# A change to a kernel

A Trainium2 kernel in raw Bass. Each change is traced through the code before it is run; then its result is given, and at the end why.

## The reference

~~~python
import numpy as np
import jax
import jax.numpy as jnp
def _softmax(x, axis=-1):
    return jax.nn.softmax(x, axis=axis)
def _gelu(x):
    return jax.nn.gelu(x, approximate=True)
def _silu(x):
    return jax.nn.silu(x)
def _sigmoid(x):
    return jax.nn.sigmoid(x)
def _layernorm(x, axis=-1, eps=1e-05):
    m = jnp.mean(x, axis=axis, keepdims=True)
    v = jnp.var(x, axis=axis, keepdims=True)
    return (x - m) / jnp.sqrt(v + eps)
def _scatter_add(tgt, idx, src, axis=0):
    return tgt.at[idx].add(src)
def _segment_sum(src, seg, n):
    return jax.ops.segment_sum(src, seg, n)
kernel_name = 'mk_sandwich_d1_jaxref_r4_2ba063'
def setup_inputs(seed: int=0):
    np.random.seed(seed)
    _w = jnp.asarray
    def _L0_attn_setup():
        import jax, jax.numpy as jnp
        import numpy as np
        N_HEAD = 16
        PAGE_SIZE = 64
        ROPE_THETA = 10000.0
        def _rope_tables(T, D, dtype):
            inv = 1.0 / ROPE_THETA ** (np.arange(0, D, 2, dtype=np.float32) / D)
            ang = np.outer(np.arange(T, dtype=np.float32), inv)
            return (jnp.asarray(np.cos(ang), dtype), jnp.asarray(np.sin(ang), dtype))
        def _apply_rope(x, cos, sin):
            x1 = x[..., 0::2]
            x2 = x[..., 1::2]
            c = cos[None, :, None, :]
            s = sin[None, :, None, :]
            out = jnp.stack([x1 * c - x2 * s, x1 * s + x2 * c], axis=-1)
            return out.reshape(x.shape)
        key = jax.random.key(seed)
        ks = jax.random.split(key, 6)
        B, T, E = (2, 512, 256)
        L = E // 2
        sc = lambda fan: 1.0 / np.sqrt(fan)
        return {'x': jax.random.normal(ks[0], (B, T, E), jnp.float32), 'wq': jax.random.normal(ks[1], (E, E), jnp.float32) * sc(E), 'w_down': jax.random.normal(ks[2], (E, L), jnp.float32) * sc(E), 'wk_up': jax.random.normal(ks[3], (L, E), jnp.float32) * sc(L), 'wv_up': jax.random.normal(ks[4], (L, E), jnp.float32) * sc(L), 'wo': jax.random.normal(ks[5], (E, E), jnp.float32) * sc(E)}
    _L0_attn_in = _L0_attn_setup()
    def _L0_ffn_setup():
        import jax, jax.numpy as jnp
        import numpy as np
        D_IN, D_HID = (256, 1024)
        def _ternary(key, shape):
            return jax.random.randint(key, shape, -1, 2).astype(jnp.float32)
        def _tlin(x, w, s):
            return jnp.einsum('bsi,oi->bso', x, w) * s
        key = jax.random.key(seed)
        ks = jax.random.split(key, 12)
        inv = lambda fan: 1.0 / np.sqrt(fan).astype(np.float32)
        return {'x': jax.random.normal(ks[0], (4, 512, D_IN), dtype=jnp.float32), 'w1_w': _ternary(ks[1], (D_HID, D_IN)), 'w1_s': jax.random.uniform(ks[2], (D_HID,), dtype=jnp.float32) * inv(D_IN), 'w2_w': _ternary(ks[3], (D_HID, D_IN)), 'w2_s': jax.random.uniform(ks[4], (D_HID,), dtype=jnp.float32) * inv(D_IN), 'h1_w': _ternary(ks[5], (D_HID, D_HID)), 'h1_s': jax.random.uniform(ks[6], (D_HID,), dtype=jnp.float32) * inv(D_HID), 'h2_w': _ternary(ks[7], (D_HID, D_HID)), 'h2_s': jax.random.uniform(ks[8], (D_HID,), dtype=jnp.float32) * inv(D_HID), 'w3_w': _ternary(ks[9], (D_IN, D_HID)), 'w3_s': jax.random.uniform(ks[10], (D_IN,), dtype=jnp.float32) * inv(D_HID)}
    _L0_ffn_in = _L0_ffn_setup()
    _d = {'L0_attn_x': _L0_attn_in['x'], 'L0_attn_wq': _L0_attn_in['wq'], 'L0_attn_w_down': _L0_attn_in['w_down'], 'L0_attn_wk_up': _L0_attn_in['wk_up'], 'L0_attn_wv_up': _L0_attn_in['wv_up'], 'L0_attn_wo': _L0_attn_in['wo'], 'L0_ffn_w1_w': _L0_ffn_in['w1_w'], 'L0_ffn_w1_s': _L0_ffn_in['w1_s'], 'L0_ffn_w2_w': _L0_ffn_in['w2_w'], 'L0_ffn_w2_s': _L0_ffn_in['w2_s'], 'L0_ffn_h1_w': _L0_ffn_in['h1_w'], 'L0_ffn_h1_s': _L0_ffn_in['h1_s'], 'L0_ffn_h2_w': _L0_ffn_in['h2_w'], 'L0_ffn_h2_s': _L0_ffn_in['h2_s'], 'L0_ffn_w3_w': _L0_ffn_in['w3_w'], 'L0_ffn_w3_s': _L0_ffn_in['w3_s']}
    _x0 = _d['L0_attn_x']
    _d['L0_attn_x'] = jax.random.normal(jax.random.fold_in(jax.random.key(seed), 1), (16, 512, 256), dtype=_x0.dtype)
    del _x0
    return _d
def reference(L0_attn_x, L0_attn_wq, L0_attn_w_down, L0_attn_wk_up, L0_attn_wv_up, L0_attn_wo, L0_ffn_w1_w, L0_ffn_w1_s, L0_ffn_w2_w, L0_ffn_w2_s, L0_ffn_h1_w, L0_ffn_h1_s, L0_ffn_h2_w, L0_ffn_h2_s, L0_ffn_w3_w, L0_ffn_w3_s):
    def _L0_attn_ref(x, wq, w_down, wk_up, wv_up, wo):
        import jax, jax.numpy as jnp
        import numpy as np
        N_HEAD = 16
        PAGE_SIZE = 64
        ROPE_THETA = 10000.0
        def _rope_tables(T, D, dtype):
            inv = 1.0 / ROPE_THETA ** (np.arange(0, D, 2, dtype=np.float32) / D)
            ang = np.outer(np.arange(T, dtype=np.float32), inv)
            return (jnp.asarray(np.cos(ang), dtype), jnp.asarray(np.sin(ang), dtype))
        def _apply_rope(x, cos, sin):
            x1 = x[..., 0::2]
            x2 = x[..., 1::2]
            c = cos[None, :, None, :]
            s = sin[None, :, None, :]
            out = jnp.stack([x1 * c - x2 * s, x1 * s + x2 * c], axis=-1)
            return out.reshape(x.shape)
        B, T, E = x.shape
        H = N_HEAD
        D = E // H
        q = (x @ wq).reshape(B, T, H, D)
        lat = x @ w_down
        k = (lat @ wk_up).reshape(B, T, H, D)
        v = (lat @ wv_up).reshape(B, T, H, D)
        cos, sin = _rope_tables(T, D, x.dtype)
        q = _apply_rope(q, cos, sin)
        k = _apply_rope(k, cos, sin)
        scale = 1.0 / jnp.sqrt(jnp.asarray(D, x.dtype))
        scores = jnp.einsum('bqhd,bkhd->bhqk', q, k) * scale
        pages = jnp.arange(T) // PAGE_SIZE
        allowed = pages[None, :] <= pages[:, None]
        scores = jnp.where(allowed[None, None], scores, jnp.finfo(scores.dtype).min)
        attn = jax.nn.softmax(scores, axis=-1)
        out = jnp.einsum('bhqk,bkhd->bqhd', attn, v).reshape(B, T, E)
        return out @ wo
    def _L0_ffn_ref(x, w1_w, w1_s, w2_w, w2_s, h1_w, h1_s, h2_w, h2_s, w3_w, w3_s):
        import jax, jax.numpy as jnp
        import numpy as np
        D_IN, D_HID = (256, 1024)
        def _ternary(key, shape):
            return jax.random.randint(key, shape, -1, 2).astype(jnp.float32)
        def _tlin(x, w, s):
            return jnp.einsum('bsi,oi->bso', x, w) * s
        h = jax.nn.silu(_tlin(x, w1_w, w1_s)) * _tlin(x, w2_w, w2_s)
        h = jax.nn.gelu(_tlin(h, h1_w, h1_s), approximate=False)
        h = jax.nn.gelu(_tlin(h, h2_w, h2_s), approximate=False)
        return _tlin(h, w3_w, w3_s)
    x = L0_attn_x
    x = x + _layernorm(_L0_attn_ref(_layernorm(x, axis=-1), L0_attn_wq, L0_attn_w_down, L0_attn_wk_up, L0_attn_wv_up, L0_attn_wo), axis=-1)
    x = x + _layernorm(_L0_ffn_ref(_layernorm(x, axis=-1), L0_ffn_w1_w, L0_ffn_w1_s, L0_ffn_w2_w, L0_ffn_w2_s, L0_ffn_h1_w, L0_ffn_h1_s, L0_ffn_h2_w, L0_ffn_h2_s, L0_ffn_w3_w, L0_ffn_w3_s), axis=-1)
    return x
_drawn_inputs = setup_inputs
def setup_inputs(seed=0):
    import zlib
    import numpy as np
    out = dict(_drawn_inputs(seed))
    spreads = {}
    factors = {}
    for name, (base, spread) in spreads.items():
        noise = np.random.default_rng([zlib.crc32(name.encode()), seed]).standard_normal(out[name].shape)
        drawn = base * np.exp(spread * noise) if base else spread * noise
        out[name] = jnp.asarray(drawn.astype(out[name].dtype))
    for name, factor in factors.items():
        out[name] = (out[name] * factor).astype(out[name].dtype)
    return out
~~~

## The kernel

This version passes the check below. Parts that the changes do not touch are left out, as marked.

~~~python
from contextlib import ExitStack
import numpy as np
import concourse.bass as bass
from concourse import mybir
F32 = mybir.dt.float32
BF16 = mybir.dt.bfloat16
ALU = mybir.AluOpType
ACT = mybir.ActivationFunctionType
AX = mybir.AxisListType
P = 128
B, T, E = 16, 512, 256
L = E // 2
H, D = 16, 16
F = 1024
PAGE = 64
TT = T // P
KE = E // P
KF = F // P
HG = 4
NG = H // HG
VW = D + 1
COL = 32
EPS = 1e-5
SCALE = float(D) ** -0.5
MASKED = -1e30
ROWS_QK = 7 * D
ROW_MASK = ROWS_QK
ROW_MAX = ROW_MASK + TT
Q_STACK = ((0, 0, 1), (0, 1, 1), (0, 2, 1), (1, 3, 1), (1, 4, 1), (1, 5, 1), (2, 6, 1))
K_STACK = ((0, 0, 3), (0, 3, 3), (0, 6, 1))
STACKS = 16 * (len(Q_STACK) + len(K_STACK))
WEIGHT_LOADS = 11
LN = TT + 7
STEPS = NG * TT
def program(nc, x, wq, wd, wk, wv, wo, w1, s1, w2, s2, h1, sh1, h2, sh2, w3, s3,
            cos, sin, qconst, kconst, ident, identb, out):
    scratch = nc.dram_tensor("qk_parts", [2, 3, 2, P, T], BF16).ap()
    max_scratch = nc.dram_tensor("max_parts", [3 * H, T], BF16).ap()
    with ExitStack() as ctx:
        def sb(name, shape, dt=F32):
            return ctx.enter_context(nc.sbuf_tensor(name, shape, dt))
        def sem(name):
            return ctx.enter_context(nc.semaphore(name))
        w1_sb, w2_sb = sb("w1_sb", [P, KE, F]), sb("w2_sb", [P, KE, F])
        h1_sb, h2_sb = sb("h1_sb", [P, KF, F]), sb("h2_sb", [P, KF, F])
        w3_sb = sb("w3_sb", [P, KF, E])
# ... lines 47 to 50 left out
        s_sb = sb("s_sb", [P, 4, KF])
        s3_sb = sb("s3_sb", [P, E])
# ... lines 53 to 61 left out
        on = sb("on", [P, TT, E])
        x1n, x1o = sb("x1n", [P, TT, E]), sb("x1o", [P, TT, E])
        turned = sb("turned", [P, KE, T])
        hid_a, hid_b = sb("hid_a", [P, KF, T]), sb("hid_b", [P, KF, T])
        probs = hid_b[:, :, :].rearrange("p (s h) t -> p s h t", s=2)
        tmp = sb("tmp", [P, 2, T])
        xt = hid_a[:, 0:TT * E // T, :].rearrange("p a (b e) -> p (a b) e", e=E)
        og = rot[:, 1, 1, :]
        mt = parts[0:3 * H, 0, 0, :]
        xnT = rot[:, 0, :, :]
        latT = rot[:, 1, 0, :]
        stage = tmp[:, :, :].rearrange("p a (b e) -> p (a b) e", e=E)
        st = [sb(f"st{n}", [P, TT, 6]) for n in range(4)]
        mv = [sb(f"mv{n}", [P, 3, TT]) for n in range(4)]
        rs = [sb(f"rs{n}", [P, TT]) for n in range(4)]
        ps = ctx.enter_context(nc.psum_tensor("ps", [P, 8, T], F32))
        ps_mt = ps[:, 4, :].bitcast(BF16)[:, 0:T]
        weights_in, wffn_in, const_in, pool_const = (sem(n) for n in
                                                     ("weights_in", "wffn_in", "const_in", "pool_const"))
        sums_clear, max_out = sem("sums_clear"), sem("max_out")
        scratch_in = [sem(f"scratch_in{n}") for n in range(2)]
        x_in, xr_in, stack_in, mrow_in, out_done = (
            sem(n) for n in ("x_in", "xr_in", "stack_in", "mrow_in", "out_done"))
# ... lines 85 to 96 left out
        onT_ps, onT_sb, wo_ps, x2T_ps, x2T_sb = (
            sem(n) for n in ("onT_ps", "onT_sb", "wo_ps", "x2T_ps", "x2T_sb"))
        l1_ps, silu_done, g1_done, l2_ps, g2_done, l3_ps, g3_done, w3_ps, w3_used = (
            sem(n) for n in ("l1_ps", "silu_done", "g1_done", "l2_ps", "g2_done", "l3_ps", "g3_done",
                             "w3_ps", "w3_used"))
        def schedule(eng, steps):
            steps(None, None, 0)
            steps(0, None, 1)
            steps(1, 0, 2)
            with eng.Fori(2, B - 1) as i:
                steps(i, i - 1, i + 1)
            steps(B - 1, B - 2, None)
            steps(None, B - 1, None)
        def later(b):
            return not (isinstance(b, int) and b == 0)
        block = ctx.enter_context(nc.Block())
        @block.sync
        def _(sp):
            def load_weights():
# ... lines 116 to 122 left out
                for dst, src in ((id_sb, ident), (idb_sb, identb)):
                    sp.dma_start(dst[:], src).then_inc(weights_in, 16)
                for n, s in enumerate((s1, s2, sh1, sh2)):
                    sp.dma_start(s_sb[:, n, :], s).then_inc(wffn_in, 16)
                sp.dma_start(s3_sb[:], s3.to_broadcast([P, E])).then_inc(wffn_in, 16)
                for dst, src in ((w1_sb, w1), (w2_sb, w2), (h1_sb, h1), (h2_sb, h2), (w3_sb, w3)):
                    sp.dma_start(dst[:], src.rearrange("(k p) n -> p k n", p=P)).then_inc(wffn_in, 16)
            def batch(dram, b):
                return dram[bass.ds(b, 1)].rearrange("a (t p) e -> p (a t) e", p=P)
            def load_x(b, f):
                if f is not None and later(f):
                    sp.wait_ge(w3_ps, TT * f)
                elif later(b):
                    sp.wait_ge(xT_ps, b)
                sp.dma_start(xt, batch(x, b)).then_inc(x_in, 16)
# ... lines 138 to 163 left out
            def store(b):
                sp.wait_ge(out_ready, b + 1)
                sp.dma_start(batch(out, b), stage).then_inc(out_done, 16)
            def steps(a, f, p):
                if p is not None:
                    load_x(p, f)
                    if not later(p):
                        load_weights()
                if a is not None:
                    reload_x(a)
                if p is not None:
                    stacks(p)
                    max_rows(p)
                if f is not None:
                    store(f)
            schedule(sp, steps)
            sp.wait_ge(out_done, 16 * B)
        @block.gpsimd
        def _(pool):
            def inverse_deviation(n, b):
                pool.wait_ge(stats[n], LN * (b + 1))
                nc.gpsimd.tensor_tensor(rs[n][:], mv[n][:, 2, :], half[:], ALU.pow).then_inc(rstd[n], 1)
            def split_rest(b, n):
                s = n % 2
                pool.wait_ge(high_done, 4 * b + n + 1)
                nc.gpsimd.tensor_tensor(rot[:, s, 1, :], rot[:, s, 0, :], parts[:, s, 0, :],
                                        ALU.subtract).then_inc(rest_done, 1)
                pool.wait_ge(rest_done, 4 * b + n + 1)
                pool.wait_ge(mid_done, 4 * b + n + 1)
                nc.gpsimd.tensor_tensor(parts[:, s, 2, :], rot[:, s, 1, :], parts[:, s, 1, :],
                                        ALU.subtract).then_inc(parts_ready, 1)
            def steps(a, f, p):
                if p is not None:
                    inverse_deviation(0, p)
                if p is not None:
                    for n in range(4):
                        split_rest(p, n)
                if a is not None:
                    inverse_deviation(1, a)
                    inverse_deviation(2, a)
                if f is not None:
                    inverse_deviation(3, f)
# ... lines 206 to 210 left out
        def _(act):
# ... lines 212 to 238 left out
            def exps(b):
                for u in range(2 * STEPS):
# ... lines 241 to 248 left out
                    nc.scalar.activation(probs[:, g % 2, two, 0:n], ps[:, two, 0:n], ACT.Exp,
                                         scale=SCALE).then_inc(exp_done, 1)
            def evac_onT(b):
                act.wait_ge(onT_ps, b + 1)
                nc.scalar.copy(turned[:], ps[:, 4:6, :]).then_inc(onT_sb, 1)
            def evac_x2T(b):
                act.wait_ge(x2T_ps, b + 1)
                nc.scalar.copy(turned[:], ps[:, 4:6, :]).then_inc(x2T_sb, 1)
            def evac_mT(b):
                act.wait_ge(mT_ps, b + 1)
                if later(b):
                    act.wait_ge(mrow_in, 16 * b)
                nc.scalar.copy(mt, ps_mt[0:3 * H]).then_inc(mT_sb, 1)
            def silu(b, m):
                act.wait_ge(l1_ps, 8 * b + m + 1)
                if m < 2 and later(b):
                    act.wait_ge(out_done, 16 * b)
                elif m >= 2:
                    act.wait_ge(g1_done, 8 * b + m - 1)
                nc.scalar.activation(tmp[:, m % 2, :], ps[:, 2 * (m % 2), :], ACT.Silu,
                                     scale=s_sb[:, 0, m:m + 1]).then_inc(silu_done, 1)
            def gelu(b, m, ready, dst, n, done):
                act.wait_ge(ready, 8 * b + m + 1)
                nc.scalar.activation(dst[:, m, :], ps[:, m % 4, :], ACT.Gelu,
                                     scale=s_sb[:, n, m:m + 1]).then_inc(done, 1)
            def steps(a, f, p):
                if f is not None:
                    keep_x1(f)
                if a is not None:
                    exps(a)
                if p is not None:
                    evac_xT(p)
                    evac_lat(p)
                    evac_v(p)
                for m in range(KF):
                    if f is not None:
                        silu(f, m)
                    if p is not None and m % 2 == 1:
                        split_high(p, m // 2)
                if a is not None:
                    evac_onT(a)
                if f is not None:
                    for m in range(KF):
                        gelu(f, m, l2_ps, hid_b, 2, g2_done)
                if a is not None:
                    evac_x2T(a)
                if f is not None:
                    for m in range(KF):
                        gelu(f, m, l3_ps, hid_a, 3, g3_done)
                if p is not None:
                    evac_mT(p)
            act.wait_ge(wffn_in, 160)
            schedule(act, steps)
        @block.vector
        def _(dve):
# ... lines 304 to 319 left out
            def normalise(n, b, dst, tiles, done):
                dve.wait_ge(rstd[n], b + 1)
                for t in range(TT):
                    nc.vector.tensor_scalar(dst(t), tiles(t), mv[n][:, 0, t:t + 1], rs[n][:, t:t + 1],
                                            ALU.subtract, ALU.mult).then_inc(done, 1)
# ... lines 325 to 327 left out
                normalise(0, b, lambda t: xt[:, t, :], lambda t: xt[:, t, :], xn_ready)
            def heads_out(b):
                for g in range(NG):
                    dve.wait_ge(av_done, STEPS * b + TT * (g + 1))
                    if g or later(b):
                        dve.wait_ge(o_ps, NG * b + g)
                    nc.vector.tensor_copy(og, ps[:, 4, :]).then_inc(o_sb, 1)
                    dve.wait_ge(o_ps, NG * b + g + 1)
                    if g or later(b):
                        dve.wait_ge(on_done, NG * b + g)
                    heads = ps[:, 5, :].rearrange("p (t h c) -> p t h c", t=TT, c=COL)
                    nc.vector.reciprocal(rsum[:], heads[:, :, :, D]).then_inc(r_done, 1)
                    dve.wait_ge(r_done, NG * b + g + 1)
                    if g == 0 and later(b):
                        dve.wait_ge(x2T_ps, b)
                    nc.vector.tensor_tensor(
                        on[:, :, g * HG * D:(g + 1) * HG * D].rearrange("p t (h d) -> p t h d", d=D),
                        heads[:, :, :, 0:D], rsum[:].unsqueeze(3).to_broadcast([P, TT, HG, D]),
                        ALU.mult).then_inc(on_done, 1)
            def rotate(b, n):
# ... lines 348 to 353 left out
                first, second = ((cos_sb, sin_sb), (sin_sb, cos_sb))[n % 2]
                nc.vector.tensor_tensor(rot[:, s, 0, :], ps[:, bank, :], first[:], ALU.mult).then_inc(terms, 1)
                nc.vector.tensor_tensor(rot[:, s, 1, :], ps[:, bank + 1, :], second[:], ALU.mult).then_inc(terms, 1)
                dve.wait_ge(terms, 8 * b + 2 * n + 2)
                nc.vector.tensor_tensor(rot[:, s, 0, :], rot[:, s, 0, :], rot[:, s, 1, :],
                                        (ALU.subtract, ALU.add)[n % 2]).then_inc(rotated, 1)
            def gate(b, m):
                dve.wait_ge(silu_done, 8 * b + m + 1)
                nc.vector.scalar_tensor_tensor(out=hid_a[:, m, :], in0=ps[:, 2 * (m % 2) + 1, :],
                                               scalar=s_sb[:, 1, m:m + 1], in1=tmp[:, m % 2, :],
                                               op0=ALU.mult, op1=ALU.mult).then_inc(g1_done, 1)
            def attn_norms(b):
                dve.wait_ge(wo_ps, b + 1)
                proj = lambda t: ps[:, 6 + t // 2, (t % 2) * E:(t % 2 + 1) * E]
                mean_variance(1, b, proj)
                normalise(1, b, lambda t: on[:, t, :], proj, x1_part)
                dve.wait_ge(x1_part, TT * (b + 1))
                dve.wait_ge(xr_in, 16 * (b + 1))
                nc.vector.tensor_tensor(x1n[:], x1n[:], on[:], ALU.add).then_inc(x1_ready, 1)
                dve.wait_ge(x1_ready, b + 1)
                mean_variance(2, b, lambda t: x1n[:, t, :])
                normalise(2, b, lambda t: on[:, t, :], lambda t: x1n[:, t, :], xn2_ready)
            def head_max(b, h2, t):
                u = TT * h2 + t
                n = P * (t + 1)
                dve.wait_ge(mx_ps, 32 * b + u + 1)
                two = slice(4 + 2 * (u % 2), 6 + 2 * (u % 2))
                nc.vector.tensor_reduce(mx[:, t, 2 * h2:2 * h2 + 2], ps[:, two, 0:n], AX.X,
                                        ALU.max).then_inc(mx_used, 1)
            def split_max(b):
# ... lines 384 to 388 left out
                dve.wait_ge(msplit, 4 * b + 2)
                nc.vector.tensor_copy(ms[:, :, 1, :], mr[:]).then_inc(msplit, 1)
                dve.wait_ge(msplit, 4 * b + 3)
                nc.vector.tensor_tensor(ms[:, :, 2, :], mr[:], ms[:, :, 1, :], ALU.subtract).then_inc(msplit, 1)
            def ffn_norm(b):
                for t in range(TT):
                    dve.wait_ge(w3_ps, TT * b + t + 1)
                    nc.vector.tensor_tensor(stage[:, t, :], ps[:, t, 0:E], s3_sb[:], ALU.mult).then_inc(w3_used, 1)
                dve.wait_ge(w3_used, TT * (b + 1))
                mean_variance(3, b, lambda t: stage[:, t, :])
                normalise(3, b, lambda t: stage[:, t, :], lambda t: stage[:, t, :], y_done)
                dve.wait_ge(y_done, TT * (b + 1))
                dve.wait_ge(x1_kept, b + 1)
                nc.vector.tensor_tensor(stage, stage, x1o[:], ALU.add).then_inc(out_ready, 1)
            def steps(a, f, p):
                if p is not None:
                    norm_x(p)
                if a is not None:
                    heads_out(a)
                for m in range(KF):
                    if f is not None:
                        gate(f, m)
                    if p is not None and m % 2 == 1:
                        rotate(p, m // 2)
                if a is not None:
                    attn_norms(a)
                if p is not None:
                    for h2 in range(H // 2):
                        for t in range(TT):
                            head_max(p, h2, t)
                    split_max(p)
                if f is not None:
                    ffn_norm(f)
            nc.vector.memset(ps[:, 4, :], 0.0).then_inc(sums_clear, 1)
            nc.vector.memset(ms[:], 0.0).then_inc(sums_clear, 1)
            dve.wait_ge(sums_clear, 2)
            dve.wait_ge(weights_in, WEIGHT_LOADS * 16)
            dve.wait_ge(wffn_in, 160)
            schedule(dve, steps)
        @block.tensor
        def _(pe):
            def transposes(src, bank):
                for k in range(KE):
                    for t in range(TT):
                        last = nc.tensor.transpose(ps[:, bank + k, t * P:(t + 1) * P],
                                                   src[:, t, k * P:(k + 1) * P], id_sb[:])
                return last
# ... lines 436 to 481 left out
            def turn_group(b, g):
                pe.wait_ge(o_sb, NG * b + g + 1)
                if g or later(b):
                    pe.wait_ge(on_done, NG * b + g)
                for t in range(TT):
                    last = nc.tensor.transpose(ps[:, 5, t * P:(t + 1) * P], og[:, t * P:(t + 1) * P], id_sb[:])
                last.then_inc(o_ps, 1)
# ... lines 489 to 499 left out
                    if gk % TT == 1 and gk > TT:
                        turn_group(b, gk // TT - 1)
                turn_group(b, NG - 1)
            def gated(b):
                pe.wait_ge(x2T_sb, b + 1)
                for m in range(KF):
                    if m >= 2:
                        pe.wait_ge(g1_done, 8 * b + m - 1)
                    for w, bank in ((w1_sb, 0), (w2_sb, 1)):
                        for k in range(KE):
                            last = nc.tensor.matmul(ps[:, 2 * (m % 2) + bank, :], w[:, k, m * P:(m + 1) * P],
                                                    turned[:, k, :], start=(k == 0), stop=(k == KE - 1))
                    last.then_inc(l1_ps, 1)
            def hidden(b, m, w, src, ready, own, done):
                pe.wait_ge(ready, 8 * (b + 1))
                if m >= 4:
                    pe.wait_ge(own, 8 * b + m - 3)
                for k in range(KF):
                    last = nc.tensor.matmul(ps[:, m % 4, :], w[:, k, m * P:(m + 1) * P], src[:, k, :],
                                            start=(k == 0), stop=(k == KF - 1))
                last.then_inc(done, 1)
            def output(b):
                pe.wait_ge(g3_done, 8 * (b + 1))
                for t in range(TT):
                    for k in range(KF):
                        last = nc.tensor.matmul(ps[:, t, 0:E], hid_a[:, k, t * P:(t + 1) * P], w3_sb[:, k, :],
                                                start=(k == 0), stop=(k == KF - 1))
                    last.then_inc(w3_ps, 1)
            def attn_out(b):
                pe.wait_ge(on_done, NG * (b + 1))
                transposes(on, 4).then_inc(onT_ps, 1)
                pe.wait_ge(onT_sb, b + 1)
                for t in range(TT):
                    for k in range(KE):
                        last = nc.tensor.matmul(ps[:, 6 + t // 2, (t % 2) * E:(t % 2 + 1) * E],
                                                turned[:, k, t * P:(t + 1) * P], wo_sb[:, k, :],
                                                start=(k == 0), stop=(k == KE - 1))
                last.then_inc(wo_ps, 1)
            def turn_x2(b):
                pe.wait_ge(xn2_ready, TT * (b + 1))
                transposes(on, 4).then_inc(x2T_ps, 1)
# ... lines 541 to 553 left out
            def turn_max(b):
                pe.wait_ge(msplit, 4 * (b + 1))
                for t in range(TT):
                    last = nc.tensor.transpose(ps_mt[:, t * P:(t + 1) * P], ms[:, t].rearrange("p r h -> p (r h)"),
                                               idb_sb[:])
                last.then_inc(mT_ps, 1)
            def steps(a, f, p):
                if a is not None:
                    attention(a, f)
                if p is not None:
                    project(p, a)
                if f is not None:
# ... lines 566 to 569 left out
                    if p is not None:
                        pe.wait_ge(v_sbs, p + 1)
                        pe.wait_ge(lat_sb, p + 1)
                    gated(f)
                if a is not None:
                    if p is not None:
                        pe.wait_ge(terms, 8 * (p + 1))
                    attn_out(a)
                if f is not None:
                    for m in range(KF):
                        hidden(f, m, h1_sb, hid_a, g1_done, g2_done, l2_ps)
                if a is not None:
                    turn_x2(a)
                    pe.wait_ge(x2T_sb, a + 1)
                for m in range(KF):
                    if f is not None:
                        hidden(f, m, h2_sb, hid_b, g2_done, g3_done, l3_ps)
                    if p is not None:
                        if m == 0 and a is None:
                            pe.wait_ge(terms, 8 * (p + 1))
                        max_scores(p, m)
                if p is not None:
                    turn_max(p)
                    pe.wait_ge(mT_sb, p + 1)
                if f is not None:
                    output(f)
            pe.wait_ge(sums_clear, 1)
            pe.wait_ge(weights_in, WEIGHT_LOADS * 16)
            pe.wait_ge(wffn_in, 160)
            schedule(pe, steps)
def tables():
    inv = 1.0 / 10000.0 ** (np.arange(0, D, 2, dtype=np.float32) / D)
    ang = np.outer(np.arange(T, dtype=np.float32), inv)
# ... lines 603 to 610 left out
def kernel(L0_attn_x, L0_attn_wq, L0_attn_w_down, L0_attn_wk_up, L0_attn_wv_up, L0_attn_wo,
# ... lines 612 to 616 left out
    cols = np.arange(E).reshape(H, D // 2, 2).transpose(2, 1, 0).reshape(E)
# ... lines 618 to 622 left out
        w1=np.asarray(L0_ffn_w1_w).T, s1=per_tile(L0_ffn_w1_s), w2=np.asarray(L0_ffn_w2_w).T,
        s2=per_tile(L0_ffn_w2_s), h1=np.asarray(L0_ffn_h1_w).T, sh1=per_tile(L0_ffn_h1_s),
        h2=np.asarray(L0_ffn_h2_w).T, sh2=per_tile(L0_ffn_h2_s), w3=np.asarray(L0_ffn_w3_w).T,
# ... lines 626 to 630 left out
    args = [nc.dram_tensor(n, a.shape, mybir.dt.from_np(a.dtype), kind="ExternalInput").ap()
            for n, a in arrays.items()]
    args.append(nc.dram_tensor("out", (B, T, E), F32, kind="ExternalOutput").ap())
# ... lines 634 to 636 left out
~~~

## The check

Each version is built for the chip and then run in the instruction-level simulator with its race detector on. The run must end, and the outputs must be finite and agree with the reference within bounds. A version can fail by a data race, a semaphore race, a deadlock, NaN or inf, wrong values, a read of memory that it has not written, or a refusal by the build. The simulator fills memory that was never written with NaN and refuses most reads of bytes that still belong to an earlier tile.

## Change 1, to the kernel above

~~~diff
--- before.py
+++ after.py
@@ -4,6 +4,8 @@
 from concourse import mybir
 F32 = mybir.dt.float32
 BF16 = mybir.dt.bfloat16
+F16 = mybir.dt.float16
+I32 = mybir.dt.int32
 ALU = mybir.AluOpType
 ACT = mybir.ActivationFunctionType
 AX = mybir.AxisListType
@@ -20,6 +22,10 @@
 NG = H // HG
 VW = D + 1
 COL = 32
+LOW = 2048.0
+S_IN, S_HID = 1.0 / 16, 1.0 / 32
+OUT_SCALE = 0.125
+SLOTS = 3
 EPS = 1e-5
 SCALE = float(D) ** -0.5
 MASKED = -1e30
@@ -62,6 +68,11 @@
         on = sb("on", [P, TT, E])
         x1n, x1o = sb("x1n", [P, TT, E]), sb("x1o", [P, TT, E])
         turned = sb("turned", [P, KE, T])
+        bad = sb("bad", [P, 32])
+        bad_row = sb("bad_row", [P, 1])
+        bad_all = sb("bad_all", [P, 1])
+        flag = sb("flag", [1, 1], I32)
+        s_sq = sb("s_sq", [P, 4, KF])
         hid_a, hid_b = sb("hid_a", [P, KF, T]), sb("hid_b", [P, KF, T])
         probs = hid_b[:, :, :].rearrange("p (s h) t -> p s h t", s=2)
         tmp = sb("tmp", [P, 2, T])
@@ -71,6 +82,14 @@
         xnT = rot[:, 0, :, :]
         latT = rot[:, 1, 0, :]
         stage = tmp[:, :, :].rearrange("p a (b e) -> p (a b) e", e=E)
+        arriving = hid_a[:, 2:2 + 2 * SLOTS, :].rearrange("p (s a) t -> p s (a t)", s=SLOTS)
+        chunks = [(w_sb, w, k, F, 1) for w_sb, w, n in ((w1_sb, w1, KE), (w2_sb, w2, KE), (h1_sb, h1, KF),
+                                                        (h2_sb, h2, KF)) for k in range(n)]
+        chunks += [(w3_sb, w3, k, E, F // E) for k in range(0, KF, F // E)]
+        def f16(tile):
+            n = tile.shape[1]
+            two = tile.bitcast(F16)
+            return two[:, 0:n], two[:, n:2 * n]
         st = [sb(f"st{n}", [P, TT, 6]) for n in range(4)]
         mv = [sb(f"mv{n}", [P, 3, TT]) for n in range(4)]
         rs = [sb(f"rs{n}", [P, TT]) for n in range(4)]
@@ -78,6 +97,11 @@
         ps_mt = ps[:, 4, :].bitcast(BF16)[:, 0:T]
         weights_in, wffn_in, const_in, pool_const = (sem(n) for n in
                                                      ("weights_in", "wffn_in", "const_in", "pool_const"))
+        chunk_in = [sem(f"chunk_in{n}") for n in range(SLOTS)]
+        converted, scales_seen, bad_summed, bad_total, flag_ready, float32_in = (
+            sem(n) for n in ("converted", "scales_seen", "bad_summed", "bad_total", "flag_ready", "float32_in"))
+        gated, split1, split2, split3, split_x, x2_done, gelu2_done, gelu3_done = (
+            sem(n) for n in ("gated", "split1", "split2", "split3", "split_x", "x2_done", "gelu2_done", "gelu3_done"))
         sums_clear, max_out = sem("sums_clear"), sem("max_out")
         scratch_in = [sem(f"scratch_in{n}") for n in range(2)]
         x_in, xr_in, stack_in, mrow_in, out_done = (
@@ -99,14 +123,26 @@
         l1_ps, silu_done, g1_done, l2_ps, g2_done, l3_ps, g3_done, w3_ps, w3_used = (
             sem(n) for n in ("l1_ps", "silu_done", "g1_done", "l2_ps", "g2_done", "l3_ps", "g3_done",
                              "w3_ps", "w3_used"))
-        def schedule(eng, steps):
-            steps(None, None, 0)
-            steps(0, None, 1)
-            steps(1, 0, 2)
-            with eng.Fori(2, B - 1) as i:
-                steps(i, i - 1, i + 1)
-            steps(B - 1, B - 2, None)
-            steps(None, B - 1, None)
+        def schedule(eng, steps, branch=False, before_general=None):
+            def rest(fast):
+                steps(1, 0, 2, fast)
+                with eng.Fori(2, B - 1) as i:
+                    steps(i, i - 1, i + 1, fast)
+                steps(B - 1, B - 2, None, fast)
+                steps(None, B - 1, None, fast)
+            steps(None, None, 0, None)
+            steps(0, None, 1, None)
+            if not branch:
+                rest(None)
+                return
+            eng.wait_ge(flag_ready, 1)
+            found = eng.value_load(flag[0:1, 0:1])
+            with eng.If(found < 1):
+                rest(True)
+            with eng.Else():
+                if before_general:
+                    before_general()
+                rest(False)
         def later(b):
             return not (isinstance(b, int) and b == 0)
         block = ctx.enter_context(nc.Block())
@@ -125,8 +161,16 @@
                 for n, s in enumerate((s1, s2, sh1, sh2)):
                     sp.dma_start(s_sb[:, n, :], s).then_inc(wffn_in, 16)
                 sp.dma_start(s3_sb[:], s3.to_broadcast([P, E])).then_inc(wffn_in, 16)
+            def load_chunks():
+                for c, (_, src, k, n, m) in enumerate(chunks):
+                    if c >= SLOTS:
+                        sp.wait_ge(converted, 3 * (c - SLOTS + 1))
+                    sp.dma_start(arriving[:, c % SLOTS, :].rearrange("p (k n) -> p k n", n=n),
+                                 src.rearrange("(k p) n -> p k n", p=P)[:, k:k + m, :]
+                                 ).then_inc(chunk_in[c % SLOTS], 16)
+            def load_float32():
                 for dst, src in ((w1_sb, w1), (w2_sb, w2), (h1_sb, h1), (h2_sb, h2), (w3_sb, w3)):
-                    sp.dma_start(dst[:], src.rearrange("(k p) n -> p k n", p=P)).then_inc(wffn_in, 16)
+                    sp.dma_start(dst[:], src.rearrange("(k p) n -> p k n", p=P)).then_inc(float32_in, 16)
             def batch(dram, b):
                 return dram[bass.ds(b, 1)].rearrange("a (t p) e -> p (a t) e", p=P)
             def load_x(b, f):
@@ -164,19 +208,21 @@
             def store(b):
                 sp.wait_ge(out_ready, b + 1)
                 sp.dma_start(batch(out, b), stage).then_inc(out_done, 16)
-            def steps(a, f, p):
+            def steps(a, f, p, fast):
                 if p is not None:
                     load_x(p, f)
                     if not later(p):
                         load_weights()
                 if a is not None:
                     reload_x(a)
+                    if not later(a):
+                        load_chunks()
                 if p is not None:
                     stacks(p)
                     max_rows(p)
                 if f is not None:
                     store(f)
-            schedule(sp, steps)
+            schedule(sp, steps, True, load_float32)
             sp.wait_ge(out_done, 16 * B)
         @block.gpsimd
         def _(pool):
@@ -192,9 +238,13 @@
                 pool.wait_ge(mid_done, 4 * b + n + 1)
                 nc.gpsimd.tensor_tensor(parts[:, s, 2, :], rot[:, s, 1, :], parts[:, s, 1, :],
                                         ALU.subtract).then_inc(parts_ready, 1)
-            def steps(a, f, p):
+            def steps(a, f, p, fast):
                 if p is not None:
                     inverse_deviation(0, p)
+                if a is not None and not later(a):
+                    pool.wait_ge(bad_summed, 1)
+                    nc.gpsimd.partition_all_reduce(bad_all[:], bad_row[:], P, bass.bass_isa.ReduceOp.add
+                                                   ).then_inc(bad_total, 1)
                 if p is not None:
                     for n in range(4):
                         split_rest(p, n)
@@ -251,9 +301,11 @@
             def evac_onT(b):
                 act.wait_ge(onT_ps, b + 1)
                 nc.scalar.copy(turned[:], ps[:, 4:6, :]).then_inc(onT_sb, 1)
-            def evac_x2T(b):
+            def evac_x2T(b, f):
                 act.wait_ge(x2T_ps, b + 1)
-                nc.scalar.copy(turned[:], ps[:, 4:6, :]).then_inc(x2T_sb, 1)
+                if f is not None:
+                    act.wait_ge(g2_done, 8 * (f + 1))
+                nc.scalar.copy(tmp[:], ps[:, 4:6, :]).then_inc(x2T_sb, 1)
             def evac_mT(b):
                 act.wait_ge(mT_ps, b + 1)
                 if later(b):
@@ -265,13 +317,19 @@
                     act.wait_ge(out_done, 16 * b)
                 elif m >= 2:
                     act.wait_ge(g1_done, 8 * b + m - 1)
+                else:
+                    act.wait_ge(x2_done, 1)
                 nc.scalar.activation(tmp[:, m % 2, :], ps[:, 2 * (m % 2), :], ACT.Silu,
                                      scale=s_sb[:, 0, m:m + 1]).then_inc(silu_done, 1)
-            def gelu(b, m, ready, dst, n, done):
+            def gelu(b, m, ready, n, done, used, before):
                 act.wait_ge(ready, 8 * b + m + 1)
-                nc.scalar.activation(dst[:, m, :], ps[:, m % 4, :], ACT.Gelu,
+                if m >= 2:
+                    act.wait_ge(used, 8 * b + m - 1)
+                else:
+                    act.wait_ge(*before)
+                nc.scalar.activation(tmp[:, m % 2, :], ps[:, m % 4, :], ACT.Gelu,
                                      scale=s_sb[:, n, m:m + 1]).then_inc(done, 1)
-            def steps(a, f, p):
+            def steps(a, f, p, fast):
                 if f is not None:
                     keep_x1(f)
                 if a is not None:
@@ -289,15 +347,16 @@
                     evac_onT(a)
                 if f is not None:
                     for m in range(KF):
-                        gelu(f, m, l2_ps, hid_b, 2, g2_done)
-                if a is not None:
-                    evac_x2T(a)
+                        gelu(f, m, l2_ps, 2, gelu2_done, g2_done, (g1_done, 8 * (f + 1)))
+                if a is not None:
+                    evac_x2T(a, f)
                 if f is not None:
                     for m in range(KF):
-                        gelu(f, m, l3_ps, hid_a, 3, g3_done)
+                        gelu(f, m, l3_ps, 3, gelu3_done, g3_done,
+                             (g2_done, 8 * (f + 1)) if a is None else (x2_done, a + 1))
                 if p is not None:
                     evac_mT(p)
-            act.wait_ge(wffn_in, 160)
+            act.wait_ge(wffn_in, 80)
             schedule(act, steps)
         @block.vector
         def _(dve):
@@ -328,6 +387,9 @@
                 normalise(0, b, lambda t: xt[:, t, :], lambda t: xt[:, t, :], xn_ready)
             def heads_out(b):
                 for g in range(NG):
+                    if not later(b):
+                        for c in range(g * len(chunks) // NG, (g + 1) * len(chunks) // NG):
+                            convert(c)
                     dve.wait_ge(av_done, STEPS * b + TT * (g + 1))
                     if g or later(b):
                         dve.wait_ge(o_ps, NG * b + g)
@@ -357,11 +419,63 @@
                 dve.wait_ge(terms, 8 * b + 2 * n + 2)
                 nc.vector.tensor_tensor(rot[:, s, 0, :], rot[:, s, 0, :], rot[:, s, 1, :],
                                         (ALU.subtract, ALU.add)[n % 2]).then_inc(rotated, 1)
-            def gate(b, m):
+            def split(src, high, low, scale, steps_done, at, done):
+                nc.vector.tensor_scalar(high, src, scale, None, ALU.mult).then_inc(steps_done, 1)
+                dve.wait_ge(steps_done, at + 1)
+                nc.vector.scalar_tensor_tensor(out=src, in0=src, scalar=scale, in1=high, op0=ALU.mult,
+                                               op1=ALU.subtract).then_inc(steps_done, 1)
+                dve.wait_ge(steps_done, at + 2)
+                nc.vector.tensor_scalar(low, src, LOW, None, ALU.mult).then_inc(done, 1)
+            def gate(b, m, fast):
                 dve.wait_ge(silu_done, 8 * b + m + 1)
-                nc.vector.scalar_tensor_tensor(out=hid_a[:, m, :], in0=ps[:, 2 * (m % 2) + 1, :],
+                dst = tmp[:, m % 2, :]
+                nc.vector.scalar_tensor_tensor(out=dst, in0=ps[:, 2 * (m % 2) + 1, :],
                                                scalar=s_sb[:, 1, m:m + 1], in1=tmp[:, m % 2, :],
-                                               op0=ALU.mult, op1=ALU.mult).then_inc(g1_done, 1)
+                                               op0=ALU.mult, op1=ALU.mult).then_inc(gated, 1)
+                dve.wait_ge(gated, 8 * b + m + 1)
+                if fast:
+                    split(dst, *f16(hid_a[:, m, :]), 1.0, split1, 16 * b + 2 * m, g1_done)
+                else:
+                    nc.vector.tensor_copy(hid_a[:, m, :], dst).then_inc(g1_done, 1)
+            def take(b, m, fast, ready, dst, scale, steps_done, done):
+                dve.wait_ge(ready, 8 * b + m + 1)
+                if fast:
+                    split(tmp[:, m % 2, :], *f16(dst[:, m, :]), scale, steps_done, 16 * b + 2 * m, done)
+                else:
+                    nc.vector.tensor_copy(dst[:, m, :], tmp[:, m % 2, :]).then_inc(done, 1)
+            def take_x2(b, fast):
+                dve.wait_ge(x2T_sb, b + 1)
+                if fast:
+                    both = turned[:].bitcast(F16)
+                    split(tmp[:], both[:, :, 0:T], both[:, :, T:2 * T], 1.0, split_x, 2 * b, x2_done)
+                else:
+                    nc.vector.tensor_copy(turned[:], tmp[:]).then_inc(x2_done, 1)
+            def convert(c):
+                w_sb, _, k, n, m = chunks[c]
+                dve.wait_ge(chunk_in[c % SLOTS], 16 * (c // SLOTS + 1))
+                w = arriving[:, c % SLOTS, :].rearrange("p (k n) -> p k n", n=n)
+                both = w_sb[:, k:k + m, :].bitcast(F16)
+                whole, low = both[:, :, 0:n], both[:, :, n:2 * n]
+                nc.vector.tensor_scalar(low, w, 1.0 / LOW, 1.0 / LOW, ALU.mult, ALU.min).then_inc(converted, 1)
+                dve.wait_ge(converted, 3 * c + 1)
+                nc.vector.tensor_scalar(whole, low, -1.0 / LOW, LOW, ALU.max, ALU.mult).then_inc(converted, 1)
+                dve.wait_ge(converted, 3 * c + 2)
+                nc.vector.scalar_tensor_tensor(out=w, in0=whole, scalar=1.0, in1=w, op0=ALU.mult,
+                                               op1=ALU.not_equal, accum_out=bad[:, c:c + 1]).then_inc(converted, 1)
+            def check_scales():
+                nc.vector.tensor_tensor(s_sq[:], s_sb[:], s_sb[:], ALU.mult).then_inc(scales_seen, 1)
+                dve.wait_ge(scales_seen, 1)
+                for n, most in ((0, S_IN), (2, S_HID)):
+                    nc.vector.tensor_scalar(s_sq[:, n:n + 2, :], s_sq[:, n:n + 2, :], most * most, None,
+                                            ALU.is_gt).then_inc(scales_seen, 1)
+                dve.wait_ge(scales_seen, 3)
+                nc.vector.tensor_reduce(bad[:, len(chunks):len(chunks) + 1],
+                                        s_sq[:].rearrange("p a k -> p (a k)"), AX.X, ALU.add).then_inc(scales_seen, 1)
+                dve.wait_ge(scales_seen, 4)
+                dve.wait_ge(converted, 3 * len(chunks))
+                nc.vector.tensor_reduce(bad_row[:], bad[:, 0:len(chunks) + 1], AX.X, ALU.add).then_inc(bad_summed, 1)
+                dve.wait_ge(bad_total, 1)
+                nc.vector.tensor_copy(flag[:], bad_all[0:1, :]).then_inc(flag_ready, 1)
             def attn_norms(b):
                 dve.wait_ge(wo_ps, b + 1)
                 proj = lambda t: ps[:, 6 + t // 2, (t % 2) * E:(t % 2 + 1) * E]
@@ -390,41 +504,53 @@
                 nc.vector.tensor_copy(ms[:, :, 1, :], mr[:]).then_inc(msplit, 1)
                 dve.wait_ge(msplit, 4 * b + 3)
                 nc.vector.tensor_tensor(ms[:, :, 2, :], mr[:], ms[:, :, 1, :], ALU.subtract).then_inc(msplit, 1)
-            def ffn_norm(b):
+            def ffn_norm(b, fast):
                 for t in range(TT):
                     dve.wait_ge(w3_ps, TT * b + t + 1)
-                    nc.vector.tensor_tensor(stage[:, t, :], ps[:, t, 0:E], s3_sb[:], ALU.mult).then_inc(w3_used, 1)
+                    nc.vector.scalar_tensor_tensor(out=stage[:, t, :], in0=ps[:, t, 0:E],
+                                                   scalar=1.0 / OUT_SCALE if fast else 1.0, in1=s3_sb[:],
+                                                   op0=ALU.mult, op1=ALU.mult).then_inc(w3_used, 1)
                 dve.wait_ge(w3_used, TT * (b + 1))
                 mean_variance(3, b, lambda t: stage[:, t, :])
                 normalise(3, b, lambda t: stage[:, t, :], lambda t: stage[:, t, :], y_done)
                 dve.wait_ge(y_done, TT * (b + 1))
                 dve.wait_ge(x1_kept, b + 1)
                 nc.vector.tensor_tensor(stage, stage, x1o[:], ALU.add).then_inc(out_ready, 1)
-            def steps(a, f, p):
+            def steps(a, f, p, fast):
                 if p is not None:
                     norm_x(p)
                 if a is not None:
                     heads_out(a)
+                    if not later(a):
+                        check_scales()
                 for m in range(KF):
                     if f is not None:
-                        gate(f, m)
+                        gate(f, m, fast)
                     if p is not None and m % 2 == 1:
                         rotate(p, m // 2)
                 if a is not None:
                     attn_norms(a)
-                if p is not None:
-                    for h2 in range(H // 2):
+                if f is not None:
+                    for m in range(KF):
+                        take(f, m, fast, gelu2_done, hid_b, 1.0, split2, g2_done)
+                if a is not None:
+                    take_x2(a, fast)
+                for m in range(KF):
+                    if p is not None:
                         for t in range(TT):
-                            head_max(p, h2, t)
+                            head_max(p, m, t)
+                    if f is not None:
+                        take(f, m, fast, gelu3_done, hid_a, OUT_SCALE if fast else 1.0, split3, g3_done)
+                if p is not None:
                     split_max(p)
                 if f is not None:
-                    ffn_norm(f)
+                    ffn_norm(f, fast)
             nc.vector.memset(ps[:, 4, :], 0.0).then_inc(sums_clear, 1)
             nc.vector.memset(ms[:], 0.0).then_inc(sums_clear, 1)
             dve.wait_ge(sums_clear, 2)
             dve.wait_ge(weights_in, WEIGHT_LOADS * 16)
-            dve.wait_ge(wffn_in, 160)
-            schedule(dve, steps)
+            dve.wait_ge(wffn_in, 80)
+            schedule(dve, steps, True)
         @block.tensor
         def _(pe):
             def transposes(src, bank):
@@ -500,31 +626,36 @@
                     if gk % TT == 1 and gk > TT:
                         turn_group(b, gk // TT - 1)
                 turn_group(b, NG - 1)
-            def gated(b):
-                pe.wait_ge(x2T_sb, b + 1)
+            def products(out_, w, cols, src, tokens, fast, weights_first=True):
+                pairs = []
+                for k in range(src.shape[1]):
+                    if fast:
+                        pairs += list(zip(f16(w[:, k, :]), f16(src[:, k, :])))
+                    else:
+                        pairs.append((w[:, k, :], src[:, k, :]))
+                for n, (w_k, src_k) in enumerate(pairs):
+                    lhs, rhs = (w_k[:, cols], src_k[:, tokens]) if weights_first else (src_k[:, tokens], w_k[:, cols])
+                    last = nc.tensor.matmul(out_, lhs, rhs, start=(n == 0), stop=(n == len(pairs) - 1))
+                return last
+            def gated_in(b, fast):
+                pe.wait_ge(x2_done, b + 1)
                 for m in range(KF):
                     if m >= 2:
-                        pe.wait_ge(g1_done, 8 * b + m - 1)
+                        pe.wait_ge(gated, 8 * b + m - 1)
                     for w, bank in ((w1_sb, 0), (w2_sb, 1)):
-                        for k in range(KE):
-                            last = nc.tensor.matmul(ps[:, 2 * (m % 2) + bank, :], w[:, k, m * P:(m + 1) * P],
-                                                    turned[:, k, :], start=(k == 0), stop=(k == KE - 1))
+                        last = products(ps[:, 2 * (m % 2) + bank, :], w, slice(m * P, (m + 1) * P),
+                                        turned, slice(0, T), fast)
                     last.then_inc(l1_ps, 1)
-            def hidden(b, m, w, src, ready, own, done):
+            def hidden(b, m, w, src, ready, own, done, fast):
                 pe.wait_ge(ready, 8 * (b + 1))
                 if m >= 4:
                     pe.wait_ge(own, 8 * b + m - 3)
-                for k in range(KF):
-                    last = nc.tensor.matmul(ps[:, m % 4, :], w[:, k, m * P:(m + 1) * P], src[:, k, :],
-                                            start=(k == 0), stop=(k == KF - 1))
-                last.then_inc(done, 1)
-            def output(b):
+                products(ps[:, m % 4, :], w, slice(m * P, (m + 1) * P), src, slice(0, T), fast).then_inc(done, 1)
+            def output(b, fast):
                 pe.wait_ge(g3_done, 8 * (b + 1))
                 for t in range(TT):
-                    for k in range(KF):
-                        last = nc.tensor.matmul(ps[:, t, 0:E], hid_a[:, k, t * P:(t + 1) * P], w3_sb[:, k, :],
-                                                start=(k == 0), stop=(k == KF - 1))
-                    last.then_inc(w3_ps, 1)
+                    products(ps[:, t, 0:E], w3_sb, slice(0, E), hid_a, slice(t * P, (t + 1) * P), fast,
+                             weights_first=False).then_inc(w3_ps, 1)
             def attn_out(b):
                 pe.wait_ge(on_done, NG * (b + 1))
                 transposes(on, 4).then_inc(onT_ps, 1)
@@ -557,7 +688,7 @@
                     last = nc.tensor.transpose(ps_mt[:, t * P:(t + 1) * P], ms[:, t].rearrange("p r h -> p (r h)"),
                                                idb_sb[:])
                 last.then_inc(mT_ps, 1)
-            def steps(a, f, p):
+            def steps(a, f, p, fast):
                 if a is not None:
                     attention(a, f)
                 if p is not None:
@@ -570,20 +701,20 @@
                     if p is not None:
                         pe.wait_ge(v_sbs, p + 1)
                         pe.wait_ge(lat_sb, p + 1)
-                    gated(f)
+                    gated_in(f, fast)
                 if a is not None:
                     if p is not None:
                         pe.wait_ge(terms, 8 * (p + 1))
                     attn_out(a)
                 if f is not None:
                     for m in range(KF):
-                        hidden(f, m, h1_sb, hid_a, g1_done, g2_done, l2_ps)
+                        hidden(f, m, h1_sb, hid_a, g1_done, gelu2_done, l2_ps, fast)
                 if a is not None:
                     turn_x2(a)
                     pe.wait_ge(x2T_sb, a + 1)
                 for m in range(KF):
                     if f is not None:
-                        hidden(f, m, h2_sb, hid_b, g2_done, g3_done, l3_ps)
+                        hidden(f, m, h2_sb, hid_b, g2_done, gelu3_done, l3_ps, fast)
                     if p is not None:
                         if m == 0 and a is None:
                             pe.wait_ge(terms, 8 * (p + 1))
@@ -592,11 +723,10 @@
                     turn_max(p)
                     pe.wait_ge(mT_sb, p + 1)
                 if f is not None:
-                    output(f)
+                    output(f, fast)
             pe.wait_ge(sums_clear, 1)
             pe.wait_ge(weights_in, WEIGHT_LOADS * 16)
-            pe.wait_ge(wffn_in, 160)
-            schedule(pe, steps)
+            schedule(pe, steps, True, lambda: pe.wait_ge(float32_in, 80))
 def tables():
     inv = 1.0 / 10000.0 ** (np.arange(0, D, 2, dtype=np.float32) / D)
     ang = np.outer(np.arange(T, dtype=np.float32), inv)
~~~

### Trace

1. The diff, in order.
- Constants: F16, I32, LOW, S_IN, S_HID, OUT_SCALE, SLOTS=3.
- Buffers: `bad`, `bad_row`, `bad_all`, `flag`, `s_sq`; `arriving`, a view of hid_a[:, 2:8]; `chunks`; `f16`; fourteen semaphores.
- `schedule`: two shared steps with fast=None, then an optional branch on `flag`.
- SP: `load_chunks` into `arriving`; `load_float32` into the weights on the Else side.
- Pool: a partition all-reduce of `bad_row`.
- ACT: x2T goes to `tmp` instead of `turned`; silu and gelu go through `tmp`.
- DVE: `split`, `gate`, `take`, `take_x2`, `convert`, `check_scales`, a scale in `ffn_norm`, and `take` interleaved with `head_max`.
- PE: `products`, `gated_in`, `hidden`, `output`, each in a float32 or an f16 form.

2. Space and views. The new buffers hold 128+4+4+4+128 bytes per partition, before any padding; that growth is small. `arriving` spans hid_a rows 2..7 and `xt` spans rows 0..1, so they are disjoint. `chunks` has 2+2+8+8+2 = 22 entries; each fills one 1024-element slot, w3 as 4×256.

3. Weight slots. SP at chunk c≥3 waits `converted` ≥ 3*(c-2). Chunk c-3 ends at exactly 3*(c-2), so c=3 waits for 3, c=12 for 30 and c=21 for 57. DVE waits `chunk_in[c % 3]` ≥ 16*(c//3+1); c=21 needs 128 on slot 0, its eighth load. The next load of a slot follows its conversion, so one semaphore has one load in flight. Closed.

4. Can SP blocking in `load_chunks` starve DVE? DVE runs `norm_x(1)` first, and its `load_x(1)` is issued before the chunks. The conversions, split 5, 6, 5, 6 over the four groups, precede each `av_done` wait. `stacks(1)` comes after, and no conversion names a stack semaphore. The left-out lines of attention(0) cannot be checked further. On the printed lines there is no cycle.

5. Does the flag add a cycle? DVE increments `bad_summed`, then waits `bad_total`. Pool reaches its wait after `inverse_deviation(0, 1)`, whose statistics come from DVE's earlier `norm_x(1)`. Pool then reduces and releases DVE. It closes.

6. What value does `flag` take? Ternary weights are -1, 0 or 1. For w=1, low is 1/2048, and whole is 1/2048*2048 = 1; for -1 it is -1, and for 0 it is 0. Every power of two here is exact in fp16, so `not_equal` yields 0. The scales are uniform below 1 times 1/16 (s1, s2) or 1/32 (sh1, sh2); their squares do not exceed `most * most`, so `is_gt` gives 0. If `accum_out` is the sum its use implies, flag is 0 and `found < 1` holds: SP, DVE and PE run `rest(True)`. Each engine waits `flag_ready` before its load.

7. `tmp` as the shared staging buffer. For f=0, silu m=0 and 1 wait `x2_done` ≥ 1, which follows the last read in `take_x2(0)`. Silu m=2 waits `g1_done` ≥ 1, the end of the gate that used slot 0. Gelu m=0 waits all eight `g1_done`; m=7 waits 6, the end of m=5 in the same slot. `evac_x2T(1, 0)` waits `g2_done` 8. The next gelu waits `x2_done` a+1. `stage` is written after `w3_ps`, which PE increments after `g3_done` 8. For f=1, `out_done` 16 covers the store that reads `stage`. No overlap remains.

8. Semaphores inside `split`. For gate m of batch b, `at` is 16*b+2*m; the two steps reach at+1 and at+2, and `done` follows the last read of `src`. For `take_x2`, `at` is 2*b. This assumes that batch 0 also increments `split_x` twice. Does it? `steps(0, None, 1, None)` calls `take_x2(0, None)`, and None takes the `else` arm: `nc.vector.tensor_copy(turned[:], tmp[:]).then_inc(x2_done, 1)`. So `split_x` stays at 0. In `steps(1, 0, 2, True)`, `take_x2(1, True)` waits `split_x` ≥ 3 after one increment has brought it to only 1. No other engine increments it, so DVE stops there for ever, if it gets there.

9. What does `turned` hold for batch 0, then? It holds 1024 float32 values per partition, not two fp16 halves. PE in `steps(1, 0, 2, True)` calls `gated_in(0, True)`, whose wait `x2_done` ≥ 1 is met by that copy. Does any line in between rewrite `turned`? `evac_onT(1)` waits `onT_ps` 2, which PE raises in `attn_out(1)`, after `gated_in(0)`. `take_x2(1)` is later still. Neither closes it.

10. Follow the read. `products` calls `f16(src[:, k, :])`: the 512 float32 words become 1024 fp16 values, of which 0:512 pair with `whole` and 512:1024 with `low`. Half of the fp16 values are the low 16 bits of a float32 normalised activation, effectively arbitrary mantissa bits. About one pattern in 32 has the five exponent bits all ones, which is inf or NaN in fp16. Two chunks of 512 words on 128 partitions give 131072 low halves, so about 4000 bad values. Each contraction sums 128 partitions over both chunks and both halves: inf times weight 0 is NaN, and NaN spreads through the sum. So l1's PSUM banks hold NaN, which silu and the gate carry on.

11. Which comes first? On PE, `gated_in(0)` precedes `attn_out(1)`, `hidden` and `turn_x2(1)`. DVE's hang in `take_x2(1)` needs `x2T_sb` 2, after `x2T_ps` 2 and all eight `g2_done` of batch 0. The NaN is therefore in PSUM and in SBUF well before the hang, on every schedule.

12. Remaining places. `gated_in` waits `gated` ≥ m-1 for m≥2, after the gate of m-2 has read its bank and silu the other, since that gate waited `silu_done`. `hidden` m≥4 waits gelu m-4 on its bank. DVE's `head_max(p, m, t)` then `take(m)` matches PE's `hidden(m)` then `max_scores(m)`: hidden(7) waits gelu 3, which needs take 1. It closes. The removed PE wait on `wffn_in` is replaced by `flag_ready`, which follows every conversion.

13. Weighing. Two faults share one cause, the shared step with fast=None before a fast branch: batch 0 meets float32 bytes read as fp16 pairs, and the `split_x` count is two short for batch 1. The NaN is met first and is certain for these weights; the hang comes behind it. Only the Else branch, or a refusal over the control-flow calls, would avoid it. The forecast is NaN or inf on the way.

Verdict before the run: it produces NaN or inf (chance of passing: 6 in 100).

### Result

The version produced NaN or inf.

~~~text
NonfiniteError: turned has 957 nan elements, 1.46026611328125%
~~~

## Trying a fix

Steps 8 to 10 found it: take_x2(0, None) copies float32 into turned, which gated_in(0, True) reads as fp16, and split_x falls two short. The message's 957 NaN elements in turned are 1.46026611328125% of 65536, one 128 by 512 fp16 view. The repair takes batch 0's x2 after the branch, in the form each side reads.

~~~diff
--- before.py
+++ after.py
@@ -124,6 +124,8 @@
             sem(n) for n in ("l1_ps", "silu_done", "g1_done", "l2_ps", "g2_done", "l3_ps", "g3_done",
                              "w3_ps", "w3_used"))
-        def schedule(eng, steps, branch=False, before_general=None):
+        def schedule(eng, steps, branch=False, before_general=None, before_rest=None):
             def rest(fast):
+                if before_rest:
+                    before_rest(fast)
                 steps(1, 0, 2, fast)
                 with eng.Fori(2, B - 1) as i:
@@ -535,5 +537,6 @@
                         take(f, m, fast, gelu2_done, hid_b, 1.0, split2, g2_done)
                 if a is not None:
-                    take_x2(a, fast)
+                    if later(a):
+                        take_x2(a, fast)
                 for m in range(KF):
                     if p is not None:
@@ -551,5 +554,5 @@
             dve.wait_ge(weights_in, WEIGHT_LOADS * 16)
             dve.wait_ge(wffn_in, 80)
-            schedule(dve, steps, True)
+            schedule(dve, steps, True, None, lambda fast: take_x2(0, fast))
         @block.tensor
         def _(pe):
~~~

Batch 0 now gets fp16 pairs on the fast side and float32 on the other, and split_x reaches 2 before batch 1 waits for 3. tmp stays intact, since silu(0, 0) waits x2_done 1; PE needs only x2T_sb in the shared step. turned is free once x2T_sb 1 is reached. The risk is a hidden race or deadlock in left-out lines, or rounding beyond the bounds. A pass is likely. Chance of passing: 84 in 100.

The patched version passed the check.

The pass confirms that batch 0's `turned` now has the format its reader expects and that the run ends; the patched version was not run on a chip. It cures the fault. Batch 0's `take_x2` now stands inside the branch, after batch 1's `head_max` and `split_max`; in change 1 it stood ahead of them. With these weights only the fast side runs, so the pass says nothing of the Else side. The `split_x` count was not tested alone. No left-out line of the shared step was shown.

## Why change 1 failed

The deciding rule, that writer and reader of a buffer agree on its format, comes from the code. The original kernel was safe because every printed access of `turned` was float32. A second rule applies to the count: a wait that reckons two increments per batch needs them from batch 0 too. A chip would read the same wrong bytes (not run).

The trace in hindsight. The forecast was right.

Step 1 is false in "fourteen semaphores": the names make 6 + 8 = 14, and `chunk_in` adds SLOTS = 3, so 17.

The result settles step 6's doubt: NaN in `turned` shows that the fast path was taken, though the step assumed `accum_out` is a sum. The report names `turned` itself, earlier than the PSUM banks of step 10. Steps 4 and 7 lean partly on left-out lines.

The second fault, `split_x` at 1 where `take_x2(1, True)` waits for 3, never showed in a run by itself.

To carry over. When a run-time flag picks a buffer's format, check that steps issued before the branch write what the branch reads in the format that the branch expects, and make every semaphore increment that the branch counts.
